# Start-up of the attention kernel reordered: weights loaded and split in per-block slices, biases packed into one load, bias-row work moved into the value-weight product, semaphores shared

A Trainium2 kernel in raw Bass, reviewed for correctness before it was run.

## The reference

~~~python
import numpy as np
import jax
import jax.numpy as jnp
def _softmax(x, axis=-1):
    return jax.nn.softmax(x, axis=axis)
def _gelu(x):
    return jax.nn.gelu(x, approximate=True)
def _silu(x):
    return jax.nn.silu(x)
def _sigmoid(x):
    return jax.nn.sigmoid(x)
def _layernorm(x, axis=-1, eps=1e-05):
    m = jnp.mean(x, axis=axis, keepdims=True)
    v = jnp.var(x, axis=axis, keepdims=True)
    return (x - m) / jnp.sqrt(v + eps)
def _scatter_add(tgt, idx, src, axis=0):
    return tgt.at[idx].add(src)
def _segment_sum(src, seg, n):
    return jax.ops.segment_sum(src, seg, n)
kernel_name = 'mk_adj_resnorm_d2_adj_r2_97ec63'
def setup_inputs(seed: int=0):
    np.random.seed(seed)
    _w = jnp.asarray
    def _rec_inputs():
        import jax
        import jax.numpy as jnp
        _gk = jax.random.key(seed)
        x = 7.22e-05 + 1 * jax.random.normal(jax.random.fold_in(_gk, 1), (4096, 512), jnp.float32)
        _w = (1.0 + jnp.arange(4096, dtype=jnp.float32)) ** (-0.5)
        _w = _w / _w.mean()
        _pij = jnp.clip(0.000488281 * _w[:, None] * _w[None, :], 0.0, 1.0)
        _a = jax.random.uniform(jax.random.fold_in(_gk, 2), (4096, 4096)) < _pij
        _af = _a.astype(jnp.float32)
        adj = _af
        return (x, adj)
    x, adj = _rec_inputs()
    def _L0_gnn_setup():
        import jax, jax.numpy as jnp
        import numpy as np
        N = 4096
        D = 512
        key = jax.random.key(seed)
        ks = jax.random.split(key, 13)
        w_scale = 1.0 / np.sqrt(D)
        inp = {'query': jax.random.normal(ks[0], (N, D), dtype=jnp.float32), 'key': jax.random.normal(ks[1], (N, D), dtype=jnp.float32), 'value': jax.random.normal(ks[2], (N, D), dtype=jnp.float32), 'adj_matrix': jax.random.randint(ks[3], (N, N), 0, 2).astype(jnp.float32), 'Wq': jax.random.normal(ks[4], (D, D), dtype=jnp.float32) * w_scale, 'bq': jax.random.normal(ks[5], (D,), dtype=jnp.float32) * 0.01, 'Wk': jax.random.normal(ks[6], (D, D), dtype=jnp.float32) * w_scale, 'bk': jax.random.normal(ks[7], (D,), dtype=jnp.float32) * 0.01, 'Wv': jax.random.normal(ks[8], (D, D), dtype=jnp.float32) * w_scale, 'bv': jax.random.normal(ks[9], (D,), dtype=jnp.float32) * 0.01, 'Wm': jax.random.normal(ks[10], (D, D), dtype=jnp.float32) * w_scale, 'bm': jax.random.normal(ks[11], (D,), dtype=jnp.float32) * 0.01}
        return inp
    _L0_gnn_all = _L0_gnn_setup()
    _L0_gnn_in = {k: v for k, v in _L0_gnn_all.items() if k in ('key', 'value', 'Wq', 'bq', 'Wk', 'bk', 'Wv', 'bv', 'Wm', 'bm')}
    del _L0_gnn_all
    def _L1_gnn_setup():
        import jax, jax.numpy as jnp
        import numpy as np
        N = 4096
        D_IN = 512
        D_OUT = 512
        key = jax.random.key(seed)
        k1, k2, k3, k4 = jax.random.split(key, 4)
        features = jax.random.normal(k1, (N, D_IN), dtype=jnp.float32)
        adj = jax.random.uniform(k2, (N, N), dtype=jnp.float32)
        W = jax.random.normal(k3, (D_OUT, D_IN), dtype=jnp.float32) * (1.0 / np.sqrt(D_IN))
        b = jax.random.normal(k4, (D_OUT,), dtype=jnp.float32) * 0.01
        return {'features': features, 'adj': adj, 'W': W, 'b': b}
    _L1_gnn_all = _L1_gnn_setup()
    _L1_gnn_in = {k: v for k, v in _L1_gnn_all.items() if k in ('W', 'b')}
    del _L1_gnn_all
    return {'x': x, 'adj': adj, 'L0_gnn_key': _L0_gnn_in['key'], 'L0_gnn_value': _L0_gnn_in['value'], 'L0_gnn_Wq': _L0_gnn_in['Wq'], 'L0_gnn_bq': _L0_gnn_in['bq'], 'L0_gnn_Wk': _L0_gnn_in['Wk'], 'L0_gnn_bk': _L0_gnn_in['bk'], 'L0_gnn_Wv': _L0_gnn_in['Wv'], 'L0_gnn_bv': _L0_gnn_in['bv'], 'L0_gnn_Wm': _L0_gnn_in['Wm'], 'L0_gnn_bm': _L0_gnn_in['bm'], 'L1_gnn_W': _L1_gnn_in['W'], 'L1_gnn_b': _L1_gnn_in['b']}
def reference(x, adj, L0_gnn_key, L0_gnn_value, L0_gnn_Wq, L0_gnn_bq, L0_gnn_Wk, L0_gnn_bk, L0_gnn_Wv, L0_gnn_bv, L0_gnn_Wm, L0_gnn_bm, L1_gnn_W, L1_gnn_b):
    import jax
    import jax.numpy as jnp
    def _L0_gnn_ref(query, key, value, adj_matrix, Wq, bq, Wk, bk, Wv, bv, Wm, bm):
        import jax, jax.numpy as jnp
        import numpy as np
        N = 4096
        D = 512
        q = query @ Wq.T + bq
        k = key @ Wk.T + bk
        v = value @ Wv.T + bv
        scale = q.shape[0] ** 0.5
        scores = jnp.einsum('nd,md->nm', q, k) / scale
        adj_scores = scores * adj_matrix
        adj_scores = jnp.where(jnp.abs(adj_scores) < 1e-05, -1000000000.0, adj_scores)
        prob = jax.nn.softmax(adj_scores, axis=-1)
        x = jnp.einsum('nm,md->nd', prob, v)
        return x @ Wm.T + bm
    def _L1_gnn_ref(features, adj, W, b):
        import jax, jax.numpy as jnp
        import numpy as np
        N = 4096
        D_IN = 512
        D_OUT = 512
        agg = adj @ features
        out = jnp.einsum('nd,od->no', agg, W) + b
        return jax.nn.relu(out)
    x = _layernorm(x + _L0_gnn_ref(x, L0_gnn_key, L0_gnn_value, adj, L0_gnn_Wq, L0_gnn_bq, L0_gnn_Wk, L0_gnn_bk, L0_gnn_Wv, L0_gnn_bv, L0_gnn_Wm, L0_gnn_bm), axis=-1)
    x = _layernorm(x + _L1_gnn_ref(x, adj, L1_gnn_W, L1_gnn_b), axis=-1)
    return x
_drawn_inputs = setup_inputs
def setup_inputs(seed=0):
    import zlib
    import numpy as np
    out = dict(_drawn_inputs(seed))
    spreads = {}
    factors = {'L0_gnn_bq': 59.846,
     'L0_gnn_bk': 64.0,
     'L0_gnn_bv': 4.564,
     'L0_gnn_bm': 4.379,
     'L1_gnn_b': 8.0}
    for name, (base, spread) in spreads.items():
        noise = np.random.default_rng([zlib.crc32(name.encode()), seed]).standard_normal(out[name].shape)
        drawn = base * np.exp(spread * noise) if base else spread * noise
        out[name] = jnp.asarray(drawn.astype(out[name].dtype))
    for name, factor in factors.items():
        out[name] = (out[name] * factor).astype(out[name].dtype)
    return out
~~~

## The kernel before

This version passed the check below.

Parts that the change does not touch are left out, as marked.

~~~python
import concourse.bass as bass
from concourse import mybir
from contextlib import ExitStack
fp32 = mybir.dt.float32
f32r = mybir.dt.float32r
fp16 = mybir.dt.float16
bf16 = mybir.dt.bfloat16
u32 = mybir.dt.uint32
ALU = mybir.AluOpType
ACT = mybir.ActivationFunctionType
AX = mybir.AxisListType
HI, LO = 0, 1
PASSES = ((HI, HI), (LO, HI), (HI, LO))
S_A, S_W, S_V, S_K, S_T, S_K2, S_V2, S_1 = 0, 3, 6, 10, 12, 13, 14, 15
S_X = (1, 2, 4, 5, 7, 8, 9, 11)
EXPONENT = 0x7F800000
TOP = 2.0 ** 14
P_SCALE = 2.0 ** 14
X_ROOT_UP, X_ROOT_DOWN = 2.0 ** -51, 2.0 ** 50
TOP_T = TOP / 2
X_BOUND = 2.0 ** 15
X_UP = 2.0 ** 9
Y_DOWN = 2.0 ** -20
ROOT_BITS = 0x7FFFFFFF
ROOT_S2 = -0.5 ** (1 / 3)
ROOT_S1 = (-ROOT_S2 / 2) ** (1 / 3)
ROOT_S0 = -(ROOT_S1 / 2) ** (1 / 3)
ROOT_SCALE = ROOT_S0 * 2.0 ** -65 / 1.4769
ROOT_STEPS = 9
def wait(eng, sem, value):
    if not isinstance(value, int) or value > 0:
        eng.wait_ge(sem, value)
def attention_then_aggregation(nc, x, x_t, adj, key_t0, key_t1, value, wq, bq, wk, bk, wv, bv, wm_t, bm, w1, b1, out):
    N, D = x.shape
    P = 128
    KD = D // P
    NT = N // P
    HALF = N // 2
    MT = HALF // P
    C = 512
    MC = HALF // C
    TC = C // P
    NG = N // C
    H = D // 2
    NP = NT // 2
    PT2 = NP // 2
    PLAIN = 2
    EARLY = 11
    PARTS = 4
    SCALE = 1.0 / float(N) ** 0.5
    EPS_SCORE = 1e-5
    MASKED = -1e9
    EPS_LN = 1e-5
    ctx = ExitStack()
    def sb(scope, name, shape, dt):
        return scope.enter_context(nc.sbuf_tensor(name, shape, dt))
    def sem(name):
        return ctx.enter_context(nc.semaphore(name))
    t_dram = nc.dram_tensor("t_dram", [NT, P, D], fp32).ap()
    vp_dram = nc.dram_tensor("vp_dram", [P, 2, MT, D], fp16).ap()
    o_dram = nc.dram_tensor("o_dram", [N, D], fp32).ap()
    adj_bf = nc.dram_tensor("adj_bf", [N, N], bf16).ap()
    x1_dram = nc.dram_tensor("x1_dram", [N, D], fp32).ap()
    yf_dram = nc.dram_tensor("yf_dram", [NT // 2, P, D], fp32).ap()
    ts_dram = nc.dram_tensor("ts_dram", [P, NT // 2, 4, 2, D // 2], fp16).ap()
    y_dram = nc.dram_tensor("y_dram", [NT, P, 2, D], fp16).ap()
    with ctx:
        ps = ctx.enter_context(nc.psum_tensor("ps", [P, 8, C], fp32))
# ... lines 69 to 130 left out
        with ExitStack() as second:
            Y = sb(second, "Y", [P, NT, 2, D], fp16)
# ... lines 133 to 149 left out
        AT = ((AT00, AT01), (AT10, AT11))
# ... lines 151 to 167 left out
        V = sb(body, "V", [P, 2, MT, D], fp16)
# ... lines 169 to 188 left out
        PT = sb(body, "PT", [P, 2, 2, MT, P], fp16)
# ... lines 190 to 202 left out
        UT = sb(body, "UT", [P, 2, 2, KD, P], fp16)
# ... lines 204 to 207 left out
        with ExitStack() as earlier:
            kv_chunk = sb(earlier, "kv_chunk", [P, TC, D], fp32)
        W1T = sb(body, "W1T", [P, 2, KD, KD, P], fp16)
        s_const, last_st = sem("ones_and_ident_made"), sem("last_results_stored")
        s_w = [sem("wq_wk_in%d" % e) for e in range(KD)]
        ch_in, vv_ld = s_w[0], s_w[1]
        s_wv, s_wm, s_bc, s_bm = sem("wv_in"), sem("wm_then_w1_in"), sem("bias_columns_in"), sem("bm_then_b1_in")
        s_wgh, s_wgp, s_bb = sem("wk_rows_weighed"), sem("wq_wm_rows_weighed"), sem("bq_bk_multiplied")
        s_whi, s_wlo = sem("raw_weights_hi"), sem("raw_weights_split")
        s_mhi, s_bsum = sem("wm_hi"), sem("bqbk_out")
        s_amm, s_araw, s_ahi, s_alo = sem("aq_made"), sem("aq_copied"), sem("aq_hi"), sem("aq_lo")
        s_rmm, s_rout, s_bqt = sem("bias_rows_made"), sem("bias_rows_out"), sem("bq_k_transposed")
        s_wmc = sem("wm_lo")
        s_vmm, s_vraw, s_vhi, s_vlo = sem("wvm_made"), sem("wvm_copied"), sem("wvm_hi"), sem("wvm_lo")
        s_bmm, s_bout = sem("bias_o_made"), sem("bias_o_out")
        s_mx, s_gsq, s_gtr, s_gm = sem("scale_columns"), sem("scale_square"), sem("scale_turned"), sem("scale_step")
        s_scaled, s_sig = sem("scale_made"), sem("score_scales_made")
        xr_in = [sem("rows_in%d" % j) for j in range(3)]
        x_sq, xt_hi, xt_lo, s_xa = sem("rows_squared"), sem("xt_hi"), sem("xt_lo"), sem("rows_scale_made")
        t_mm, t_ev = sem("t_mm"), sem("t_copied")
        t_st = [sem("t_st%d" % b) for b in range(2)]
        key_in = [sem("keys_then_y_in%d" % q) for q in range(MC)]
# ... lines 230 to 246 left out
        pl_in = [sem("probT_lo_in%d" % b) for b in range(2)]
        p_use, o_mm = sem("probT_used"), sem("output_made")
        u_ev, u_mg = sem("first_half_copied"), sem("halves_merged")
        o_st = [sem("output_stored%d" % b) for b in range(2)]
        kv_ld, b_hi, b_lo = sem("second_half_in"), sem("second_half_hi"), sem("second_half_lo")
        v1_st = sem("second_values_stored")
        vp_in = [sem("vp_in%d" % c) for c in range(MC)]
        m_step, m_w = sem("merge_step"), sem("merge_maximum_and_weights")
        u_hi, u_lo = sem("merged_hi"), sem("merged_lo")
        uh_in = [sem("mergedT_hi_in%d" % b) for b in range(2)]
        ul_in = [sem("mergedT_lo_in%d" % b) for b in range(2)]
        z_mm, s_z, xb = sem("z_made"), sem("z_out"), sem("bias_added")
        r_step = sem("row_deviation_step")
# ... lines 260 to 275 left out
        BT = 4
        BS, BU, BZ, BY = 0, 4, 6, 7
        def scale_bank(k):
            return k % 4
        SCALE_AT = {(0, 1): S_X[1], (0, 3): S_W, (2, 2): S_V, (5, 2): S_K}
# ... lines 281 to 286 left out
        MAXIMA_MADE = {S_A: 1, S_W: 2, S_V: 3, S_K: 4, S_T: 6, S_K2: 7, S_V2: 8, S_1: 9}
        MAXIMA, SPLIT = 4, NT // 2
        VALUE_HIGH = {2: (0,), 3: (1,), 4: (2,), 5: (3,)}
        VALUE_LOW = {3: (0,), 4: (1,), 5: (2,), 6: (3,)}
# ... lines 291 to 294 left out
        with nc.Block() as block:
            @block.sync
            def _(sp):
                for e in range(KD):
                    sp.dma_start(wa[:, e, :], wq[e * P:(e + 1) * P, :]).then_inc(s_w[e], 16)
                    sp.dma_start(wb[:, e, :], wk[e * P:(e + 1) * P, :]).then_inc(s_w[e], 16)
                with nc.allow_non_contiguous_dma(reason="three bias vectors, once"):
                    for n, b in enumerate((bq, bk, bv)):
                        sp.dma_start(bcol[:, n, :], b.rearrange("(k p) -> p k", p=P)).then_inc(s_bc, 16)
                def rows_in(G):
                    wait(sp, xt_lo, G - 2)
                    sp.dma_start(xraw[:, G % 3, :, :], x_t[G, :, :, :]).then_inc(xr_in[G % 3], 16)
                sp.dma_start(wd[:, :, :], wm_t.rearrange("(e p) o -> p e o", p=P)).then_inc(s_wm, 16)
                sp.dma_start(wc[:, :, :], wv.rearrange("(e p) d -> p e d", p=P)).then_inc(s_wv, 16)
                rows_in(0)
                sp.dma_start(bias_o[:, :], bm.rearrange("(a n) -> a n", a=1).to_broadcast([P, D])).then_inc(s_bm, 16)
                for G in range(1, NG):
                    rows_in(G)
                def load_t(g, n):
                    wait(sp, t_lo, g)
# ... lines 315 to 327 left out
                def turn_prob(g, b):
# ... lines 329 to 334 left out
                    sp.wait_ge(p_lo, g + 1)
                    sp.dma_start_transpose(PT[:, b, LO, :, :], Phl[:, b, LO, :]).then_inc(pl_in[b], 16)
                def store_first(g, n, b):
                    sp.wait_ge(u_ev, g + 1)
# ... lines 339 to 385 left out
                    for b in range(2):
                        first_step(2 * i + b, b, i, chunk=i - MAXIMA // 2)
                for g in range(MAXIMA + 2 * MC, SPLIT):
                    first_step(g, g % 2, g // 2)
                    if g == MAXIMA + 2 * MC:
                        sp.wait_ge(kv_mx, 4 * MC)
                        sp.dma_start(w1_raw[:, :, :], w1.rearrange("(o p) e -> p o e", p=P)).then_inc(s_wm, 16)
                load_key(0)
                load_value(0)
                for b in range(2):
                    first_step(SPLIT + b, b, SPLIT // 2, tile=b)
                with sp.Fori(SPLIT // 2 + 1, NT // 2 - 1) as i:
                    for b in range(2):
# ... lines 399 to 406 left out
                def load_second_values(c):
# ... lines 408 to 411 left out
                    sp.dma_start(V[:, :, c * TC:(c + 1) * TC, :], vp_dram[:, :, c * TC:(c + 1) * TC, :])\
                      .then_inc(vp_in[c], 16)
                def load_o(g, n, b):
                    wait(sp, u_lo, g - NT - 1)
# ... lines 416 to 419 left out
                def turn_x1(n):
# ... lines 421 to 427 left out
                    sp.wait_ge(x1_lo, n + 1)
                    sp.dma_start_transpose(x1T[:, LO, :, :], x1hl[:, LO, :]).then_inc(x1t_in, 16)
                def store_y(n):
                    sp.wait_ge(y_lo, n + 1)
# ... lines 432 to 512 left out
                FIRST = NP + TC
# ... lines 514 to 573 left out
            def _(pool):
                nc.gpsimd.memset(ident[:, :], 0.0).then_inc(s_const, 1)
                nc.gpsimd.memset(ones[:, :], 1.0).then_inc(s_const, 1)
                pool.wait_ge(s_const, 2)
                nc.gpsimd.affine_select(out=ident[:, :], in_=ident[:, :], compare_op=ALU.not_equal, fill=1.0,
                                        base=0, pattern=[[-1, P]], channel_multiplier=1).then_inc(s_const, 1)
                def load_values(q):
                    if q == 0:
                        pool.wait_ge(s_wlo, 2 * KD)
                        pool.wait_ge(s_wgh, KD)
                    elif q == 1:
                        pool.wait_ge(s_wlo, 2 * KD + 1)
                    elif q == 2:
                        pool.wait_ge(s_wmc, 1)
                        pool.wait_ge(s_wgp, 2 * KD - 1)
                    else:
                        pool.wait_ge(s_wlo, 2 * KD)
                        pool.wait_ge(s_wgp, 4 * KD - 2)
                    pool.dma_start(vraw[q][:, :, :], value[q * C:(q + 1) * C, :].rearrange("(k p) d -> p k d", p=P))\
                        .then_inc(v_in[q], 16)
                def load_keys(q):
                    pool.dma_start(keyn[:, q, :, :], key_t0[q, :, :, :]).then_inc(key_in[q], 16)
                def store_t(G):
                    b = G % 2
# ... lines 598 to 600 left out
                def weigh_rows(b, raw, done):
                    nc.gpsimd.tensor_scalar(weighed[:, b, :], raw[:, 0, :], bcol[:, b, 0:1], None, ALU.mult).then_inc(s_wgp, 1)
                    for e in range(1, KD):
                        pool.wait_ge(s_wgp, done + 2 * e - 1)
                        nc.gpsimd.tensor_scalar(product_row[:, :], raw[:, e, :], bcol[:, b, e:e + 1], None, ALU.mult)\
                            .then_inc(s_wgp, 1)
                        pool.wait_ge(s_wgp, done + 2 * e)
                        nc.gpsimd.tensor_tensor(weighed[:, b, :], weighed[:, b, :], product_row[:, :], ALU.add).then_inc(s_wgp, 1)
                pool.wait_ge(s_bc, 48)
                pool.wait_ge(s_wm, 16)
                weigh_rows(2, wd, 0)
                pool.wait_ge(s_wv, 16)
                for q in range(3):
                    load_values(q)
                load_keys(0)
                weigh_rows(1, wa, 2 * KD - 1)
                load_values(3)
                store_t(0)
# ... lines 619 to 674 left out
            def _(pe):
                def bias_row(bank, b):
                    return nc.tensor.matmul(ps[:, bank, :], ones[:, :], weighed[:, b, :], start=True, stop=True)
                def scale_turn(k, bank=None):
                    pe.wait_ge(s_gsq, turned(k))
                    nc.tensor.transpose(ps[:, scale_bank(k) if bank is None else bank, 0:P], gsq[:, :], ident[:, :]).then_inc(s_gtr, 1)
                for q, (u, w) in enumerate(PASSES):
                    if q == 0:
                        pe.wait_ge(s_whi, 2)
                    else:
                        pe.wait_ge(s_wlo, q)
                    for d in range(KD):
                        nc.tensor.matmul(ps[:, d, :], wq_s[:, u, 0, d * P:(d + 1) * P], wk_s[:, w, 0, :], start=(q == 0), stop=False)
                for e in range(1, KD):
                    pe.wait_ge(s_wlo, 2 * (e + 1))
                    for d in range(KD):
                        for q, (u, w) in enumerate(PASSES):
                            last = nc.tensor.matmul(ps[:, d, :], wq_s[:, u, e, d * P:(d + 1) * P], wk_s[:, w, e, :],
                                                    start=False, stop=(e == KD - 1 and q == 2))
                        if e == KD - 1:
                            last.then_inc(s_amm, 1)
                pe.wait_ge(s_const, 3)
                pe.wait_ge(s_wgh, KD)
                bias_row(4, 0).then_inc(s_rmm, 1)
                pe.wait_ge(s_bb, 1)
                nc.tensor.matmul(ps[:, 6, 0:KD], ones[:, :], bb[:, :], start=True, stop=True).then_inc(s_rmm, 1)
                pe.wait_ge(s_wmc, 1)
                pe.wait_ge(s_wlo, 2 * KD + 1)
                for d in range(KD):
                    pe.wait_ge(s_araw, d + 1)
                    for e in range(KD):
                        for q, (u, w) in enumerate(PASSES):
                            last = nc.tensor.matmul(ps[:, d, :], wv_s[:, u, e, d * P:(d + 1) * P], wmT_s[:, w, e, :],
                                                    start=(e == 0 and q == 0), stop=(e == KD - 1 and q == 2))
                        if (d, e) == (1, 0):
                            scale_turn(S_A, 7)
                        if (d, e) == (2, 0):
                            scale_turn(S_X[0], 7)
                        if (d, e) == (2, 2):
                            pe.wait_ge(s_rout, 1)
                            for k in range(KD):
                                turned_bias = nc.tensor.transpose(ps[:, 4, k * P:(k + 1) * P], xu0[:, k * P:(k + 1) * P], ident[:, :])
                            turned_bias.then_inc(s_bqt, 1)
                    last.then_inc(s_vmm, 1)
                def queries(G, e):
# ... lines 720 to 724 left out
                    if G == 0 and e == 2:
                        pe.wait_ge(s_rout, 3)
                        pe.wait_ge(s_wgp, 2 * KD - 1)
                        bias_row(1, 2).then_inc(s_bmm, 1)
                    if G == 1 and e == 2:
                        pe.wait_ge(s_wgp, 4 * KD - 2)
                        pe.wait_ge(s_scaled, S_W + 1)
                        bias_row(3, 1).then_inc(s_rmm, 1)
                    wait(pe, t_ev, KD * (G - 1) + e + 1)
                    n = 0
# ... lines 735 to 751 left out
                def scores(g, b, half):
                    pe.wait_ge(t_lo, g + 1)
                    KT = KT1 if half else KT0
# ... lines 755 to 766 left out
                def weigh(g, b, j):
# ... lines 768 to 772 left out
                        elif isinstance(g, int):
                            pe.wait_ge(u_ev, g - 1)
                    for m in range(MT):
                        if isinstance(g, int) and g == 0 and m == 0:
                            pe.wait_ge(v_lo, MC)
                        if isinstance(g, int) and g == NT and m % TC == 0:
                            pe.wait_ge(vp_in[m // TC], 16)
                        for q, (s, v) in enumerate(PASSES):
                            last = nc.tensor.matmul(ps[:, BU + b, :], PT[:, b, s, m, :], V[:, v, m, :],
                                                    start=(m == 0 and q == 0), stop=(m == MT - 1 and q == 2))
                        if m % TC == TC - 1:
                            last.then_inc(o_mm, 1) if m == MT - 1 else last.then_inc(p_use, 1)
                def weigh_first(g, b, j):
                    pe.wait_ge(u_ev, g - 1)
# ... lines 787 to 959 left out
            def _(act):
# ... lines 961 to 966 left out
                def rows_high(G):
                    act.wait_ge(s_scaled, S_X[G] + 1)
                    wait(act, t_mm, KD * (G - 1))
                    nc.scalar.activation(xT[:, G % 2, HI, :, :].rearrange("p k d -> p (k d)"),
                                         xraw[:, G % 3, :, :].rearrange("p k d -> p (k d)"),
                                         ACT.Copy, scale=up[:, S_X[G]:S_X[G] + 1]).then_inc(xt_hi, 1)
                for e in range(KD):
                    act.wait_ge(s_w[e], 32)
                    nc.scalar.activation(wq_s[:, HI, e, :], wa[:, e, :], ACT.Copy).then_inc(s_whi, 1)
                    nc.scalar.activation(wk_s[:, HI, e, :], wb[:, e, :], ACT.Copy).then_inc(s_whi, 1)
                act.wait_ge(s_wm, 16)
                nc.scalar.activation(wmT_s[:, HI, :, :].rearrange("p k d -> p (k d)"), wd[:, :, :].rearrange("p k d -> p (k d)"),
                                     ACT.Copy).then_inc(s_mhi, 1)
                act.wait_ge(s_wv, 16)
                nc.scalar.activation(wv_s[:, HI, :, :].rearrange("p k d -> p (k d)"), wc[:, :, :].rearrange("p k d -> p (k d)"),
                                     ACT.Copy).then_inc(s_whi, 1)
                for d in range(KD):
                    act.wait_ge(s_amm, d + 1)
                    nc.scalar.activation(araw[:, d, :], ps[:, d, :], ACT.Copy, scale=SCALE).then_inc(s_araw, 1)
                rows_squares(0)
                act.wait_ge(s_scaled, S_A + 1)
                nc.scalar.activation(Aq[:, HI, :, :].rearrange("p k d -> p (k d)"), araw[:, :, :].rearrange("p k d -> p (k d)"),
                                     ACT.Copy, scale=up[:, S_A:S_A + 1]).then_inc(s_ahi, 1)
                rows_high(0)
                def wvm_out(d):
                    act.wait_ge(s_vmm, d + 1)
                    nc.scalar.activation(wvm_raw[:, d, :], ps[:, d, :], ACT.Copy).then_inc(s_vraw, 1)
                for d in range(2):
                    wvm_out(d)
# ... lines 996 to 998 left out
                def t_out(G, e):
# ... lines 1000 to 1007 left out
                    nc.scalar.activation(tq[:, b, :, e * P:(e + 1) * P],
                                         ps[:, BT + e, :].rearrange("p (j n) -> p j n", n=P),
                                         ACT.Identity, bias=bq_k[:, e, :], scale=dxa[:, G:G + 1]).then_inc(t_ev, 1)
                def key_high(q):
                    act.wait_ge(key_in[q], 16)
                    act.wait_ge(v_lo, MC)
                    act.wait_ge(s_scaled, S_K + 1)
                    nc.scalar.activation(KT0[:, HI, :, q * C:(q + 1) * C], keyn[:, q, :, :],
                                         ACT.Copy, scale=up[:, S_K:S_K + 1]).then_inc(k_hi, 1)
                def value_high(q):
                    act.wait_ge(v_in[q], 16)
# ... lines 1019 to 1175 left out
                FIRST = NP + TC
# ... lines 1177 to 1186 left out
                def signed_high(m):
                    act.wait_ge(t_sub, 4 * (m + 1))
                    nc.scalar.activation((Ta, Tb)[m // PT2][:, m % PT2, :, HI, :], Tf[:, m % 2, :, :], ACT.Copy).then_inc(t_hi2, 1)
                weights(2 * NT - 1, 1)
                x1_high(NT - 3, 1)
# ... lines 1192 to 1204 left out
                def copy_first_product(q):
                    act.wait_ge(s_prod, 7 * q + 1)
                    if not isinstance(q, int) or q > 0:
                        act.wait_ge(c_step, 11 * (q - 1) + 3)
                    nc.scalar.activation(p1[:, :], ps[:, 0, :], ACT.Copy).then_inc(s_cp, 1)
                for q in range(2):
                    copy_first_product(q)
# ... lines 1212 to 1214 left out
            def _(dve):
                def raw_split(weight, raw, e, count):
                    dve.wait_ge(s_whi, count)
                    nc.vector.tensor_tensor(weight[:, LO, e, :], raw[:, e, :], weight[:, HI, e, :].bitcast(fp32),
                                            ALU.subtract).then_inc(s_wlo, 1)
                for e in range(KD):
                    raw_split(wq_s, wa, e, 2 * e + 1)
                    raw_split(wk_s, wb, e, 2 * e + 2)
                dve.wait_ge(s_bc, 48)
                nc.vector.tensor_tensor(bb[:, :], bcol[:, 0, :], bcol[:, 1, :], ALU.mult).then_inc(s_bb, 1)
                nc.vector.tensor_scalar(weighed[:, 0, :], wb[:, 0, :], bcol[:, 0, 0:1], None, ALU.mult).then_inc(s_wgh, 1)
                for e in range(1, KD):
                    dve.wait_ge(s_wgh, e)
                    nc.vector.scalar_tensor_tensor(out=weighed[:, 0, :], in0=wb[:, e, :], scalar=bcol[:, 0, e:e + 1],
                                                   in1=weighed[:, 0, :], op0=ALU.mult, op1=ALU.add).then_inc(s_wgh, 1)
                dve.wait_ge(s_mhi, 1)
                nc.vector.tensor_tensor(wmT_s[:, LO, :, :].rearrange("p k d -> p (k d)"), wd[:, :, :].rearrange("p k d -> p (k d)"),
                                        wmT_s[:, HI, :, :].rearrange("p k d -> p (k d)").bitcast(fp32),
                                        ALU.subtract).then_inc(s_wmc, 1)
                dve.wait_ge(s_whi, 2 * KD + 1)
                nc.vector.tensor_tensor(wv_s[:, LO, :, :].rearrange("p k d -> p (k d)"), wc[:, :, :].rearrange("p k d -> p (k d)"),
                                        wv_s[:, HI, :, :].rearrange("p k d -> p (k d)").bitcast(fp32),
                                        ALU.subtract).then_inc(s_wlo, 1)
                def chunk_maximum(count, src, column):
                    dve.wait_ge(count, 16)
                    nc.vector.tensor_reduce(mcol[:, column:column + 1], src.rearrange("p k d -> p (k d)"), AX.X, ALU.max,
                                            apply_absolute_value=True).then_inc(kv_mx, 1)
                def key_maximum(q):
                    chunk_maximum(key_in[q], keyn[:, q, :, :], q)
                def value_maximum(q):
                    chunk_maximum(v_in[q], vraw[q][:, :, :], MC + q)
                def scale_square(k, columns, ready, count):
                    dve.wait_ge(ready, count)
                    nc.vector.tensor_reduce(mx[:, k:k + 1], columns, AX.X, ALU.max, apply_absolute_value=True)\
                             .then_inc(s_mx, 1)
                    dve.wait_ge(s_mx, MAXIMA_MADE[k])
                    spread(mx[:, k:k + 1])
                def spread(column):
                    nc.vector.tensor_scalar(gsq[:, :], ones[:, :], column, 2.0 ** -30, ALU.mult, ALU.max).then_inc(s_gsq, 1)
                def rows_square(G):
                    dve.wait_ge(x_sq, G + 1)
                    spread(xsq[:, G:G + 1])
                def queries_scale():
                    dve.wait_ge(s_xa, NG)
                    nc.vector.tensor_reduce(mx[:, S_T:S_T + 1], dxa[:, :], AX.X, ALU.max).then_inc(s_mx, 1)
                    dve.wait_ge(s_mx, MAXIMA_MADE[S_T] - 1)
                    nc.vector.tensor_scalar(gm[:, S_T:S_T + 1], mx[:, S_T:S_T + 1], a_bound[:, 0:1], bqmax[:, 0:1],
                                            ALU.mult, ALU.max).then_inc(s_mx, 1)
                    dve.wait_ge(s_mx, MAXIMA_MADE[S_T])
                    powers(S_T, steps(S_T), TOP_T)
                def powers(k, done, top):
                    nc.vector.tensor_scalar(up[:, k:k + 1].bitcast(u32), gm[:, k:k + 1].bitcast(u32), EXPONENT, EXPONENT,
                                            ALU.bitwise_and, ALU.bitwise_xor).then_inc(s_gm, 1)
                    nc.vector.tensor_scalar(down[:, k:k + 1].bitcast(u32), gm[:, k:k + 1].bitcast(u32), EXPONENT, None,
                                            ALU.bitwise_and).then_inc(s_gm, 1)
                    dve.wait_ge(s_gm, done + 2)
                    nc.vector.tensor_scalar(down[:, k:k + 1], down[:, k:k + 1], 1.0 / top, None, ALU.mult)
                    nc.vector.tensor_scalar(up[:, k:k + 1], up[:, k:k + 1], top / 2, None, ALU.mult).then_inc(s_scaled, 1)
                def largest(k, bank=None):
                    dve.wait_ge(s_gtr, turned(k))
                    nc.vector.tensor_reduce(gm[:, k:k + 1], ps[:, scale_bank(k) if bank is None else bank, 0:P], AX.X, ALU.max)\
                             .then_inc(s_gm, 1)
# ... lines 1277 to 1280 left out
                def rows_scale(G, bank=None):
                    k = S_X[G]
                    largest(k, bank)
                    nc.vector.tensor_scalar(gm[:, k:k + 1].bitcast(u32), gm[:, k:k + 1].bitcast(u32), 1, ROOT_BITS,
                                            ALU.logical_shift_right, ALU.bitwise_xor).then_inc(s_gm, 1)
                    dve.wait_ge(s_gm, steps(k) + 2)
                    nc.vector.tensor_scalar(down[:, k:k + 1].bitcast(u32), gm[:, k:k + 1].bitcast(u32), EXPONENT, EXPONENT,
                                            ALU.bitwise_and, ALU.bitwise_xor).then_inc(s_gm, 1)
                    nc.vector.tensor_scalar(up[:, k:k + 1].bitcast(u32), gm[:, k:k + 1].bitcast(u32), EXPONENT, None,
                                            ALU.bitwise_and).then_inc(s_gm, 1)
                    dve.wait_ge(s_gm, steps(k) + 4)
                    nc.vector.tensor_scalar(up[:, k:k + 1], up[:, k:k + 1], X_ROOT_UP, None, ALU.mult).then_inc(s_scaled, 1)
                    nc.vector.tensor_scalar(dxa[:, G:G + 1], down[:, k:k + 1], down[:, S_A:S_A + 1], X_ROOT_DOWN,
                                            ALU.mult, ALU.mult).then_inc(s_xa, 1)
                def rows_low(G):
                    dve.wait_ge(xt_hi, G + 1)
                    nc.vector.scalar_tensor_tensor(out=xT[:, G % 2, LO, :, :].rearrange("p k d -> p (k d)"),
                                                   in0=xraw[:, G % 3, :, :].rearrange("p k d -> p (k d)"),
                                                   scalar=up[:, S_X[G]:S_X[G] + 1],
                                                   in1=xT[:, G % 2, HI, :, :].rearrange("p k d -> p (k d)"),
                                                   op0=ALU.mult, op1=ALU.subtract).then_inc(xt_lo, 1)
                def key_low(q):
                    dve.wait_ge(k_hi, q + 1)
                    nc.vector.scalar_tensor_tensor(out=KT0[:, LO, :, q * C:(q + 1) * C], in0=keyn[:, q, :, :],
                                                   scalar=up[:, S_K:S_K + 1], in1=KT0[:, HI, :, q * C:(q + 1) * C],
                                                   op0=ALU.mult, op1=ALU.subtract).then_inc(k_lo, 1)
                def value_low(q):
                    dve.wait_ge(v_hi, q + 1)
                    nc.vector.scalar_tensor_tensor(out=V[:, LO, q * TC:(q + 1) * TC, :].rearrange("p k d -> p (k d)"),
                                                   in0=vraw[q][:, :, :].rearrange("p k d -> p (k d)"),
                                                   scalar=up[:, S_V:S_V + 1],
                                                   in1=V[:, HI, q * TC:(q + 1) * TC, :].rearrange("p k d -> p (k d)"),
                                                   op0=ALU.mult, op1=ALU.subtract).then_inc(v_lo, 1)
                def t_low(g, b):
                    dve.wait_ge(t_hi, g + 1)
                    nc.vector.scalar_tensor_tensor(out=thl[:, b, LO, :], in0=t_in[:, :], scalar=up[:, S_T:S_T + 1],
                                                   in1=thl[:, b, HI, :], op0=ALU.mult, op1=ALU.subtract).then_inc(t_lo, 1)
                dve.wait_ge(s_const, 2)
                scale_square(S_A, araw[:, :, :].rearrange("p k d -> p (k d)"), s_araw, KD)
                dve.wait_ge(s_rmm, 1)
                nc.vector.tensor_scalar(xu0[:, :], ps[:, 4, :], SCALE, None, ALU.mult).then_inc(s_rout, 1)
                scale_made(S_A, 7)
                rows_square(0)
                rows_scale(0, 7)
                dve.wait_ge(s_ahi, 1)
                nc.vector.scalar_tensor_tensor(out=Aq[:, LO, :, :].rearrange("p k d -> p (k d)"),
                                               in0=araw[:, :, :].rearrange("p k d -> p (k d)"), scalar=up[:, S_A:S_A + 1],
                                               in1=Aq[:, HI, :, :].rearrange("p k d -> p (k d)"),
                                               op0=ALU.mult, op1=ALU.subtract).then_inc(s_alo, 1)
                dve.wait_ge(s_bqt, 1)
                nc.vector.tensor_copy(bq_k[:, :, :], ps[:, 4, :].rearrange("p (k n) -> p k n", n=P)[:, :, 0:1])\
                         .then_inc(s_rout, 1)
                rows_low(0)
                rows_square(1)
                dve.wait_ge(s_rmm, 2)
                nc.vector.tensor_scalar(bb[:, :], ps[:, 6, 0:KD], SCALE, None, ALU.mult).then_inc(s_rout, 1)
                dve.wait_ge(s_rout, 3)
                nc.vector.reduce_sum(bqbk[:, :], bb[:, :], AX.X).then_inc(s_bsum, 1)
                nc.vector.tensor_reduce(bqmax[:, :], xu0[:, :], AX.X, ALU.max, apply_absolute_value=True).then_inc(s_bsum, 1)
                dve.wait_ge(s_scaled, S_A + 1)
                nc.vector.tensor_scalar(a_bound[:, :], gm[:, S_A:S_A + 1], up[:, S_A:S_A + 1], X_BOUND * D, ALU.mult, ALU.mult)\
                         .then_inc(s_bsum, 1)
                value_maximum(0)
                dve.wait_ge(s_bsum, 3)
                for G in range(NG):
                    if G + 1 < NG:
                        rows_scale(G + 1)
                    if G == 0:
                        scale_square(S_W, wvm_raw[:, :, :].rearrange("p k d -> p (k d)"), s_vraw, KD)
                        dve.wait_ge(s_bmm, 1)
                        dve.wait_ge(s_bm, 16)
                        nc.vector.tensor_tensor(bias_o[:, :], ps[:, 1, :], bias_o[:, :], ALU.add).then_inc(s_bout, 1)
                    if G == 2:
                        value_maximum(3)
                        scale_square(S_V, mcol[:, MC:2 * MC], kv_mx, MC)
                        dve.wait_ge(s_vhi, 1)
                        nc.vector.scalar_tensor_tensor(out=Wvm[:, LO, :, :].rearrange("p k d -> p (k d)"),
                                                       in0=wvm_raw[:, :, :].rearrange("p k d -> p (k d)"),
                                                       scalar=up[:, S_W:S_W + 1],
                                                       in1=Wvm[:, HI, :, :].rearrange("p k d -> p (k d)"),
                                                       op0=ALU.mult, op1=ALU.subtract).then_inc(s_vlo, 1)
                    if G == 5:
                        scale_square(S_K, mcol[:, 0:MC], kv_mx, 2 * MC)
# ... lines 1364 to 1571 left out
                AHEAD = 2
# ... lines 1573 to 1682 left out
                with dve.Fori(SPLIT // 2 + 1, NT // 2 - 1) as i:
                    for b in range(2):
                        first_step(2 * i + b, b, i, True, tile=2 * i + b - SPLIT)
                first_step(NT - 2, 0, NT // 2 - 1, True, tile=MT - 2)
                first_step(NT - 1, 1, NT // 2 - 1, False, tile=MT - 1)
                second_step(0, 0, NT // 2, False, False, False, True)
                dve.wait_ge(s_wm, 32)
                nc.vector.tensor_reduce(mcol[:, 0:1], w1_raw[:, :, :].rearrange("p k d -> p (k d)"), AX.X, ALU.max,
                                        apply_absolute_value=True).then_inc(w_mx, 1)
                scale_square(S_1, mcol[:, 0:1], w_mx, 1)
                second_step(1, 1, NT // 2, True, False, False, True)
                scale_made(S_1, BY)
                dve.wait_ge(s_scaled, S_1 + 1)
# ... lines 1696 to 1698 left out
                nc.vector.scalar_tensor_tensor(out=w1hl[:, LO, :, :].rearrange("p k d -> p (k d)"),
                                               in0=w1_raw[:, :, :].rearrange("p k d -> p (k d)"), scalar=up[:, S_1:S_1 + 1],
                                               in1=w1hl[:, HI, :, :].rearrange("p k d -> p (k d)"),
                                               op0=ALU.mult, op1=ALU.subtract).then_inc(w_lo, 1)
                second_step(3, 1, NT // 2 + 1, True, True, False, True)
                for b in range(2):
                    second_step(4 + b, b, NT // 2 + 2, True, True, True, True)
                FIRST = NP + TC
# ... lines 1707 to 1930 left out
def kernel(**inputs):
# ... lines 1932 to 1935 left out
        n, d = a.shape
        return a.reshape(n // rows, rows, d // 128, 128).transpose(0, 3, 2, 1)
    x, key = inputs["x"], inputs["L0_gnn_key"]
    half = key.shape[0] // 2
    laid_out = [("x", x), ("x_t", blocks(x, 512)), ("adj", inputs["adj"]),
                ("key_t0", blocks(key[:half], 512)), ("key_t1", blocks(key[half:], 128))]
    for name in ("value", "Wq", "bq", "Wk", "bk", "Wv", "bv"):
        laid_out.append((name, inputs["L0_gnn_" + name]))
    laid_out += [("wm_t", inputs["L0_gnn_Wm"].T), ("bm", inputs["L0_gnn_bm"]), ("W", inputs["L1_gnn_W"]), ("b", inputs["L1_gnn_b"])]
    nc = _bacc.Bacc("TRN2", target_bir_lowering=False, num_devices=1)
    arrays, args = {}, []
    for name, a in laid_out:
        a = _np.ascontiguousarray(a)
        arrays["in_" + name] = a
        args.append(nc.dram_tensor("in_" + name, a.shape, mybir.dt.from_np(a.dtype), kind="ExternalInput").ap())
    args.append(nc.dram_tensor("out_0", (4096, 512), fp32, kind="ExternalOutput").ap())
# ... lines 1952 to 1955 left out
~~~

## The change

The change shortens the prologue: in the Wv·Wm product TensorE now waits for the split of each 128-row block of Wm and Wv as it reaches that block, instead of for the whole weights. Wm and Wv are loaded, rounded and split block by block, the three biases arrive in one contiguous transfer laid out on the host, and the maximum of Aq is taken slice by slice as the slices are copied out. The weighting of Wk's rows by bq and the two small bias matmuls leave the critical path and are interleaved with the product. The four new load semaphores are used again later for the second half of the values, so the semaphore total does not grow.

~~~diff
--- before.py
+++ after.py
@@ -29,9 +29,9 @@
 ROOT_STEPS = 9
 def wait(eng, sem, value):
     if not isinstance(value, int) or value > 0:
         eng.wait_ge(sem, value)
-def attention_then_aggregation(nc, x, x_t, adj, key_t0, key_t1, value, wq, bq, wk, bk, wv, bv, wm_t, bm, w1, b1, out):
+def attention_then_aggregation(nc, x, x_t, adj, key_t0, key_t1, value, wq, wk, wv, biases, wm_t, bm, w1, b1, out):
     N, D = x.shape
     P = 128
     KD = D // P
     NT = N // P
@@ -210,18 +210,19 @@
         W1T = sb(body, "W1T", [P, 2, KD, KD, P], fp16)
         s_const, last_st = sem("ones_and_ident_made"), sem("last_results_stored")
         s_w = [sem("wq_wk_in%d" % e) for e in range(KD)]
         ch_in, vv_ld = s_w[0], s_w[1]
-        s_wv, s_wm, s_bc, s_bm = sem("wv_in"), sem("wm_then_w1_in"), sem("bias_columns_in"), sem("bm_then_b1_in")
+        s_bc, s_bm, s_w1 = sem("bias_columns_in"), sem("bm_then_b1_in"), sem("w1_in")
+        s_wvm = [sem("wm_wv_then_vp_in%d" % e) for e in range(KD)]
         s_wgh, s_wgp, s_bb = sem("wk_rows_weighed"), sem("wq_wm_rows_weighed"), sem("bq_bk_multiplied")
         s_whi, s_wlo = sem("raw_weights_hi"), sem("raw_weights_split")
         s_mhi, s_bsum = sem("wm_hi"), sem("bqbk_out")
         s_amm, s_araw, s_ahi, s_alo = sem("aq_made"), sem("aq_copied"), sem("aq_hi"), sem("aq_lo")
         s_rmm, s_rout, s_bqt = sem("bias_rows_made"), sem("bias_rows_out"), sem("bq_k_transposed")
         s_wmc = sem("wm_lo")
         s_vmm, s_vraw, s_vhi, s_vlo = sem("wvm_made"), sem("wvm_copied"), sem("wvm_hi"), sem("wvm_lo")
         s_bmm, s_bout = sem("bias_o_made"), sem("bias_o_out")
-        s_mx, s_gsq, s_gtr, s_gm = sem("scale_columns"), sem("scale_square"), sem("scale_turned"), sem("scale_step")
+        s_amx, s_mx, s_gsq, s_gtr, s_gm = sem("aq_maxima"), sem("scale_columns"), sem("scale_square"), sem("scale_turned"), sem("scale_step")
         s_scaled, s_sig = sem("scale_made"), sem("score_scales_made")
         xr_in = [sem("rows_in%d" % j) for j in range(3)]
         x_sq, xt_hi, xt_lo, s_xa = sem("rows_squared"), sem("xt_hi"), sem("xt_lo"), sem("rows_scale_made")
         t_mm, t_ev = sem("t_mm"), sem("t_copied")
@@ -249,9 +250,9 @@
         u_ev, u_mg = sem("first_half_copied"), sem("halves_merged")
         o_st = [sem("output_stored%d" % b) for b in range(2)]
         kv_ld, b_hi, b_lo = sem("second_half_in"), sem("second_half_hi"), sem("second_half_lo")
         v1_st = sem("second_values_stored")
-        vp_in = [sem("vp_in%d" % c) for c in range(MC)]
+        vp_in = s_wvm
         m_step, m_w = sem("merge_step"), sem("merge_maximum_and_weights")
         u_hi, u_lo = sem("merged_hi"), sem("merged_lo")
         uh_in = [sem("mergedT_hi_in%d" % b) for b in range(2)]
         ul_in = [sem("mergedT_lo_in%d" % b) for b in range(2)]
@@ -297,16 +298,15 @@
             def _(sp):
                 for e in range(KD):
                     sp.dma_start(wa[:, e, :], wq[e * P:(e + 1) * P, :]).then_inc(s_w[e], 16)
                     sp.dma_start(wb[:, e, :], wk[e * P:(e + 1) * P, :]).then_inc(s_w[e], 16)
-                with nc.allow_non_contiguous_dma(reason="three bias vectors, once"):
-                    for n, b in enumerate((bq, bk, bv)):
-                        sp.dma_start(bcol[:, n, :], b.rearrange("(k p) -> p k", p=P)).then_inc(s_bc, 16)
+                sp.dma_start(bcol[:, :, :], biases[:, :, :]).then_inc(s_bc, 16)
+                for e in range(KD):
+                    sp.dma_start(wd[:, e, :], wm_t[e * P:(e + 1) * P, :]).then_inc(s_wvm[e], 16)
+                    sp.dma_start(wc[:, e, :], wv[e * P:(e + 1) * P, :]).then_inc(s_wvm[e], 16)
                 def rows_in(G):
                     wait(sp, xt_lo, G - 2)
                     sp.dma_start(xraw[:, G % 3, :, :], x_t[G, :, :, :]).then_inc(xr_in[G % 3], 16)
-                sp.dma_start(wd[:, :, :], wm_t.rearrange("(e p) o -> p e o", p=P)).then_inc(s_wm, 16)
-                sp.dma_start(wc[:, :, :], wv.rearrange("(e p) d -> p e d", p=P)).then_inc(s_wv, 16)
                 rows_in(0)
                 sp.dma_start(bias_o[:, :], bm.rearrange("(a n) -> a n", a=1).to_broadcast([P, D])).then_inc(s_bm, 16)
                 for G in range(1, NG):
                     rows_in(G)
@@ -388,9 +388,9 @@
                 for g in range(MAXIMA + 2 * MC, SPLIT):
                     first_step(g, g % 2, g // 2)
                     if g == MAXIMA + 2 * MC:
                         sp.wait_ge(kv_mx, 4 * MC)
-                        sp.dma_start(w1_raw[:, :, :], w1.rearrange("(o p) e -> p o e", p=P)).then_inc(s_wm, 16)
+                        sp.dma_start(w1_raw[:, :, :], w1.rearrange("(o p) e -> p o e", p=P)).then_inc(s_w1, 16)
                 load_key(0)
                 load_value(0)
                 for b in range(2):
                     first_step(SPLIT + b, b, SPLIT // 2, tile=b)
@@ -581,11 +581,11 @@
                     if q == 0:
                         pool.wait_ge(s_wlo, 2 * KD)
                         pool.wait_ge(s_wgh, KD)
                     elif q == 1:
-                        pool.wait_ge(s_wlo, 2 * KD + 1)
+                        pool.wait_ge(s_wlo, 3 * KD)
                     elif q == 2:
-                        pool.wait_ge(s_wmc, 1)
+                        pool.wait_ge(s_wmc, KD)
                         pool.wait_ge(s_wgp, 2 * KD - 1)
                     else:
                         pool.wait_ge(s_wlo, 2 * KD)
                         pool.wait_ge(s_wgp, 4 * KD - 2)
@@ -605,12 +605,12 @@
                         nc.gpsimd.tensor_scalar(product_row[:, :], raw[:, e, :], bcol[:, b, e:e + 1], None, ALU.mult)\
                             .then_inc(s_wgp, 1)
                         pool.wait_ge(s_wgp, done + 2 * e)
                         nc.gpsimd.tensor_tensor(weighed[:, b, :], weighed[:, b, :], product_row[:, :], ALU.add).then_inc(s_wgp, 1)
-                pool.wait_ge(s_bc, 48)
-                pool.wait_ge(s_wm, 16)
+                pool.wait_ge(s_bc, 16)
+                pool.wait_ge(s_wmc, KD)
+                pool.wait_ge(s_wlo, 3 * KD)
                 weigh_rows(2, wd, 0)
-                pool.wait_ge(s_wv, 16)
                 for q in range(3):
                     load_values(q)
                 load_keys(0)
                 weigh_rows(1, wa, 2 * KD - 1)
@@ -693,25 +693,27 @@
                                                     start=False, stop=(e == KD - 1 and q == 2))
                         if e == KD - 1:
                             last.then_inc(s_amm, 1)
                 pe.wait_ge(s_const, 3)
-                pe.wait_ge(s_wgh, KD)
-                bias_row(4, 0).then_inc(s_rmm, 1)
-                pe.wait_ge(s_bb, 1)
-                nc.tensor.matmul(ps[:, 6, 0:KD], ones[:, :], bb[:, :], start=True, stop=True).then_inc(s_rmm, 1)
-                pe.wait_ge(s_wmc, 1)
-                pe.wait_ge(s_wlo, 2 * KD + 1)
                 for d in range(KD):
                     pe.wait_ge(s_araw, d + 1)
                     for e in range(KD):
+                        if d == 0:
+                            pe.wait_ge(s_wmc, e + 1)
+                            pe.wait_ge(s_wlo, 2 * KD + e + 1)
                         for q, (u, w) in enumerate(PASSES):
                             last = nc.tensor.matmul(ps[:, d, :], wv_s[:, u, e, d * P:(d + 1) * P], wmT_s[:, w, e, :],
                                                     start=(e == 0 and q == 0), stop=(e == KD - 1 and q == 2))
-                        if (d, e) == (1, 0):
+                        if (d, e) == (0, 3):
                             scale_turn(S_A, 7)
+                        if (d, e) == (1, 3):
+                            scale_turn(S_X[0], 7)
                         if (d, e) == (2, 0):
-                            scale_turn(S_X[0], 7)
-                        if (d, e) == (2, 2):
+                            pe.wait_ge(s_wgh, KD)
+                            bias_row(4, 0).then_inc(s_rmm, 1)
+                            pe.wait_ge(s_bb, 1)
+                            nc.tensor.matmul(ps[:, 6, 0:KD], ones[:, :], bb[:, :], start=True, stop=True).then_inc(s_rmm, 1)
+                        if (d, e) == (3, 0):
                             pe.wait_ge(s_rout, 1)
                             for k in range(KD):
                                 turned_bias = nc.tensor.transpose(ps[:, 4, k * P:(k + 1) * P], xu0[:, k * P:(k + 1) * P], ident[:, :])
                             turned_bias.then_inc(s_bqt, 1)
@@ -775,9 +777,9 @@
                     for m in range(MT):
                         if isinstance(g, int) and g == 0 and m == 0:
                             pe.wait_ge(v_lo, MC)
                         if isinstance(g, int) and g == NT and m % TC == 0:
-                            pe.wait_ge(vp_in[m // TC], 16)
+                            pe.wait_ge(vp_in[m // TC], 32 + 16)
                         for q, (s, v) in enumerate(PASSES):
                             last = nc.tensor.matmul(ps[:, BU + b, :], PT[:, b, s, m, :], V[:, v, m, :],
                                                     start=(m == 0 and q == 0), stop=(m == MT - 1 and q == 2))
                         if m % TC == TC - 1:
@@ -973,14 +975,12 @@
                 for e in range(KD):
                     act.wait_ge(s_w[e], 32)
                     nc.scalar.activation(wq_s[:, HI, e, :], wa[:, e, :], ACT.Copy).then_inc(s_whi, 1)
                     nc.scalar.activation(wk_s[:, HI, e, :], wb[:, e, :], ACT.Copy).then_inc(s_whi, 1)
-                act.wait_ge(s_wm, 16)
-                nc.scalar.activation(wmT_s[:, HI, :, :].rearrange("p k d -> p (k d)"), wd[:, :, :].rearrange("p k d -> p (k d)"),
-                                     ACT.Copy).then_inc(s_mhi, 1)
-                act.wait_ge(s_wv, 16)
-                nc.scalar.activation(wv_s[:, HI, :, :].rearrange("p k d -> p (k d)"), wc[:, :, :].rearrange("p k d -> p (k d)"),
-                                     ACT.Copy).then_inc(s_whi, 1)
+                for e in range(KD):
+                    act.wait_ge(s_wvm[e], 32)
+                    nc.scalar.activation(wmT_s[:, HI, e, :], wd[:, e, :], ACT.Copy).then_inc(s_mhi, 1)
+                    nc.scalar.activation(wv_s[:, HI, e, :], wc[:, e, :], ACT.Copy).then_inc(s_whi, 1)
                 for d in range(KD):
                     act.wait_ge(s_amm, d + 1)
                     nc.scalar.activation(araw[:, d, :], ps[:, d, :], ACT.Copy, scale=SCALE).then_inc(s_araw, 1)
                 rows_squares(0)
@@ -1219,23 +1219,22 @@
                                             ALU.subtract).then_inc(s_wlo, 1)
                 for e in range(KD):
                     raw_split(wq_s, wa, e, 2 * e + 1)
                     raw_split(wk_s, wb, e, 2 * e + 2)
-                dve.wait_ge(s_bc, 48)
+                dve.wait_ge(s_bc, 16)
                 nc.vector.tensor_tensor(bb[:, :], bcol[:, 0, :], bcol[:, 1, :], ALU.mult).then_inc(s_bb, 1)
-                nc.vector.tensor_scalar(weighed[:, 0, :], wb[:, 0, :], bcol[:, 0, 0:1], None, ALU.mult).then_inc(s_wgh, 1)
-                for e in range(1, KD):
-                    dve.wait_ge(s_wgh, e)
-                    nc.vector.scalar_tensor_tensor(out=weighed[:, 0, :], in0=wb[:, e, :], scalar=bcol[:, 0, e:e + 1],
-                                                   in1=weighed[:, 0, :], op0=ALU.mult, op1=ALU.add).then_inc(s_wgh, 1)
-                dve.wait_ge(s_mhi, 1)
-                nc.vector.tensor_tensor(wmT_s[:, LO, :, :].rearrange("p k d -> p (k d)"), wd[:, :, :].rearrange("p k d -> p (k d)"),
-                                        wmT_s[:, HI, :, :].rearrange("p k d -> p (k d)").bitcast(fp32),
-                                        ALU.subtract).then_inc(s_wmc, 1)
-                dve.wait_ge(s_whi, 2 * KD + 1)
-                nc.vector.tensor_tensor(wv_s[:, LO, :, :].rearrange("p k d -> p (k d)"), wc[:, :, :].rearrange("p k d -> p (k d)"),
-                                        wv_s[:, HI, :, :].rearrange("p k d -> p (k d)").bitcast(fp32),
-                                        ALU.subtract).then_inc(s_wlo, 1)
+                for e in range(KD):
+                    dve.wait_ge(s_mhi, e + 1)
+                    nc.vector.tensor_tensor(wmT_s[:, LO, e, :], wd[:, e, :], wmT_s[:, HI, e, :].bitcast(fp32),
+                                            ALU.subtract).then_inc(s_wmc, 1)
+                    raw_split(wv_s, wc, e, 2 * KD + e + 1)
+                def weigh_row(e):
+                    if e == 0:
+                        nc.vector.tensor_scalar(weighed[:, 0, :], wb[:, 0, :], bcol[:, 0, 0:1], None, ALU.mult).then_inc(s_wgh, 1)
+                    else:
+                        dve.wait_ge(s_wgh, e)
+                        nc.vector.scalar_tensor_tensor(out=weighed[:, 0, :], in0=wb[:, e, :], scalar=bcol[:, 0, e:e + 1],
+                                                       in1=weighed[:, 0, :], op0=ALU.mult, op1=ALU.add).then_inc(s_wgh, 1)
                 def chunk_maximum(count, src, column):
                     dve.wait_ge(count, 16)
                     nc.vector.tensor_reduce(mcol[:, column:column + 1], src.rearrange("p k d -> p (k d)"), AX.X, ALU.max,
                                             apply_absolute_value=True).then_inc(kv_mx, 1)
@@ -1315,14 +1314,22 @@
                     dve.wait_ge(t_hi, g + 1)
                     nc.vector.scalar_tensor_tensor(out=thl[:, b, LO, :], in0=t_in[:, :], scalar=up[:, S_T:S_T + 1],
                                                    in1=thl[:, b, HI, :], op0=ALU.mult, op1=ALU.subtract).then_inc(t_lo, 1)
                 dve.wait_ge(s_const, 2)
-                scale_square(S_A, araw[:, :, :].rearrange("p k d -> p (k d)"), s_araw, KD)
+                for d in range(KD):
+                    dve.wait_ge(s_araw, d + 1)
+                    nc.vector.tensor_reduce(mcol[:, 2 * MC + d:2 * MC + d + 1], araw[:, d, :], AX.X, ALU.max,
+                                            apply_absolute_value=True).then_inc(s_amx, 1)
+                scale_square(S_A, mcol[:, 2 * MC:2 * MC + KD], s_amx, KD)
+                for e in range(2):
+                    weigh_row(e)
+                scale_made(S_A, 7)
+                rows_square(0)
+                for e in range(2, KD):
+                    weigh_row(e)
+                rows_scale(0, 7)
                 dve.wait_ge(s_rmm, 1)
                 nc.vector.tensor_scalar(xu0[:, :], ps[:, 4, :], SCALE, None, ALU.mult).then_inc(s_rout, 1)
-                scale_made(S_A, 7)
-                rows_square(0)
-                rows_scale(0, 7)
                 dve.wait_ge(s_ahi, 1)
                 nc.vector.scalar_tensor_tensor(out=Aq[:, LO, :, :].rearrange("p k d -> p (k d)"),
                                                in0=araw[:, :, :].rearrange("p k d -> p (k d)"), scalar=up[:, S_A:S_A + 1],
                                                in1=Aq[:, HI, :, :].rearrange("p k d -> p (k d)"),
@@ -1685,9 +1692,9 @@
                         first_step(2 * i + b, b, i, True, tile=2 * i + b - SPLIT)
                 first_step(NT - 2, 0, NT // 2 - 1, True, tile=MT - 2)
                 first_step(NT - 1, 1, NT // 2 - 1, False, tile=MT - 1)
                 second_step(0, 0, NT // 2, False, False, False, True)
-                dve.wait_ge(s_wm, 32)
+                dve.wait_ge(s_w1, 16)
                 nc.vector.tensor_reduce(mcol[:, 0:1], w1_raw[:, :, :].rearrange("p k d -> p (k d)"), AX.X, ALU.max,
                                         apply_absolute_value=True).then_inc(w_mx, 1)
                 scale_square(S_1, mcol[:, 0:1], w_mx, 1)
                 second_step(1, 1, NT // 2, True, False, False, True)
@@ -1938,10 +1945,11 @@
     x, key = inputs["x"], inputs["L0_gnn_key"]
     half = key.shape[0] // 2
     laid_out = [("x", x), ("x_t", blocks(x, 512)), ("adj", inputs["adj"]),
                 ("key_t0", blocks(key[:half], 512)), ("key_t1", blocks(key[half:], 128))]
-    for name in ("value", "Wq", "bq", "Wk", "bk", "Wv", "bv"):
+    for name in ("value", "Wq", "Wk", "Wv"):
         laid_out.append((name, inputs["L0_gnn_" + name]))
+    laid_out.append(("biases", _np.stack([inputs["L0_gnn_" + b].reshape(-1, 128).T for b in ("bq", "bk", "bv")], axis=1)))
     laid_out += [("wm_t", inputs["L0_gnn_Wm"].T), ("bm", inputs["L0_gnn_bm"]), ("W", inputs["L1_gnn_W"]), ("b", inputs["L1_gnn_b"])]
     nc = _bacc.Bacc("TRN2", target_bir_lowering=False, num_devices=1)
     arrays, args = {}, []
     for name, a in laid_out:
~~~

## The check

The check is the build for the chip, then a run in the instruction-level simulator with its race detector on. The run must end, and the outputs must be finite and agree with the reference within bounds. The ways it can end:

A. it passes
B. a data race: two accesses to the same memory (SBUF, PSUM or DRAM) that nothing orders, a PSUM bank conflict among them
C. a semaphore race: a wait that different increments can meet, or an increment or clear that is not ordered with a wait and can change what the wait sees
D. deadlock or hang: instructions wait on each other for ever, whether the build finds the cycle, the simulator stops, or the run times out
E. NaN or inf turns up in an output or on the way
F. wrong values: finite, but they differ from the reference by more than the check allows
G. a read of memory that was never written or still holds another tile's data, or an access out of bounds
H. the build refuses the kernel: no space, an operand or instruction that the hardware rules do not allow, or a check of the builder such as low-precision accumulation
I. the chip stops the program with an error

## The review, before the run

**Arguments and layout.** The host order `value, Wq, Wk, Wv, biases, wm_t, bm, W, b` matches the new signature. Each bias becomes `reshape(-1,128).T`, i.e. [128,4]. Stacking on axis 1 gives [128,3,4] with element (p,n,k) = b_n[128k+p], which is what the old `"(k p) -> p k"` loads produced. One DMA gives 16, and both visible waits on `s_bc` are now 16.

**`s_wvm[e]`.** The two loads add 16 each and ACT waits for 32, so neither load alone can satisfy it. The third increment comes from `load_second_values`, and PE waits for `32 + 16`. KD = MC = 4, so the alias lines up. That DMA is issued far downstream of ACT's wait, so it cannot stand in for a missing first load. `s_w[0]` and `s_w[1]` are already reused this way.

**Split counts.** `s_whi` reaches 8, then 9..12, and `raw_split(wv_s, wc, e, 2 * KD + e + 1)` matches. `s_wlo` ends at 12 = 3·KD and `s_wmc` at 4. At d = 0, PE waits `e + 1` and `2 * KD + e + 1` before reading block e. Both HI halves are covered through DVE's own waits.

**Overwritten raw weights.** `wb` is now read later, but `load_values(0)` still waits `s_wgh, KD`. `wc` waits `3 * KD`, while `wd` waits `s_wmc, KD` and `s_wgp`. Pool's read of `wd` follows `s_wmc, KD`, which implies all four loads landed.

**Cycle hunt.**
- PE (0,3) needs `gsq` for S_A. That needs all four `s_araw`, which depend on the finished Aq product and, through ACT's earlier waits on `s_wvm[e]`, on the Wm and Wv loads, which SP issues without a wait.
- DVE then does `weigh_row` 0–1, `scale_made(S_A, 7)` (released by (0,3)), `rows_square(0)` and `weigh_row` 2–3. It waits at `rows_scale(0, 7)`, released by (1,3).
- PE (2,0) needs `s_wgh` = 4, already issued before that wait.
- DVE then takes `s_rmm` 1 and gives `s_rout` 1, and (3,0) consumes it and gives `s_bqt`.
- ACT's `rows_high(0)` and `wvm_out` follow without a back edge.

**PSUM.**
- Bank 7 is rewritten for S_X[0] only after the `s_gsq` that follows DVE's read.
- Bank 4 goes from bias row to `xu0` to transposes to `bq_k`, chained by `s_rmm`, `s_rout`, `s_bqt`. The next user, `queries(0, 0)`, must already have been ordered after the `bq_k` copy, whose place before `rows_low(0)` is unchanged.
- Bank 6 is guarded by `s_rout, 3`.
- Banks 0–3 keep `s_araw` and `s_vmm`. `last.then_inc(s_vmm, 1)` is now attached after a turn has been emitted for d = 0 and 1, but `last` is still the final matmul of its bank.

**Scale bookkeeping.** The order S_A, S_X[0], S_X[1] is kept, so `turned` and `steps` should hold. `scale_square(S_A, ...)` still adds one to `s_mx`, as `MAXIMA_MADE[S_A]` = 1 requires. DVE waits `s_amx, KD` before reading the four partial maxima, and a maximum of maxima is exact.

**Bias buffers.** `bb` is overwritten only after `s_rmm, 2`. `weighed[:, 0, :]` is complete at `s_wgh` = 4, and each accumulation waits for the one before.

**W1.** The load and its only visible wait both moved to `s_w1` at 16. Any leftover `s_wm` in unseen code would be a name error.

**Least trusted place.** `mcol[:, 2 * MC + d:2 * MC + d + 1]` uses columns 8..11 and the allocation is not shown. The first-half maxima fill only 0..7. The `kv_mx, 4 * MC` count suggests 16 columns, and the diff leaves the allocation alone. An eight-column buffer would be refused or read out of bounds. Next comes any unseen wait on `vp_in` still at 16, which would pass too early.

Numerics are unchanged: same products, same passes, same scales.

Chances: A 83, B 4, C 3, D 3, E 1, F 2, G 1, H 3, I 0.

Forecast: A

## The result

The version passed the check. It also gave the right result on a Trainium2 chip.

## Which parts matter

Each of these was run through the same check:

- the change without its part at lines 697 to 713 (from `pe.wait_ge(s_wgh, KD)`) of the kernel before: deadlocked ("DeadlockException: Deadlock detected! / simulate(): machine quiescent with 29 timeline(s) still parked — deadlock: /   core 0 I-1383: parked on SemWait { wait: SyncWait { sync_type: semaphore, id: 113, ant_name: Some("wk_rows_weighed"), wait_mode: sem_ge_imm, wait_value: Some(4), wait_reg: None }, receive_overhead_ns: 8 }")

## Why

**The one run that decides something.** The part taken out restores the old PE order around the Wv·Wm product and keeps the new DVE order. It deadlocked, with a wait on "wk_rows_weighed" for 4 still parked.

- On PE in that mixture, `pe.wait_ge(s_wgh, KD)` stands before the whole `d` loop. `scale_turn(S_A, 7)` comes later, at the old `(d, e) == (1, 0)`.
- On DVE, `weigh_row` runs for e = 0 and 1, then `scale_made(S_A, 7)` comes, and only after it `for e in range(2, KD)`. So `s_wgh` stands at 2.
- PE waits for rows 2 and 3, which DVE issues after `scale_made`. DVE waits there for the turn, which PE issues after its own wait.

The tool text names only the `s_wgh` wait. DVE's end of the cycle is read from the code order and from `largest`, which waits on `s_gtr`; the body of `scale_made` is left out and is taken to call it.

**Why the full change does not lock.** The handshakes stand in the same order on both engines:

| PE | DVE |
|---|---|
| (0,3) turn of S_A | maxima, `weigh_row` 0–1, `scale_made(S_A, 7)` |
| (1,3) turn of S_X[0] | `rows_square(0)`, `weigh_row` 2–3, `rows_scale(0, 7)` |
| (2,0) `bias_row(4, 0)`, needs `s_wgh` 4 | wait for `s_rmm` 1, then `xu0`, giving `s_rout` 1 |
| (3,0) bias turns, need `s_rout` 1 | wait for `s_bqt`, then `bq_k` |

In the table, each PE wait needs from DVE only work that stands before DVE's next wait on PE. ACT adds no back edge. `rows_high(0)` waits for the scale that (1,3) releases, and PE's product loop waits on `s_araw`, all four of which ACT gives before that. Moving the (3,0) turns ahead of (1,3) would close another cycle, because `s_rout` 1 follows `rows_scale(0, 7)`; not run.

**Split weights.** `s_wlo` is 8 after Wq and Wk. Block e of Wv brings it to 8 + e + 1, which is PE's `2 * KD + e + 1`. Keeping the old `s_wmc` 1 and `s_wlo` 9 would cover block 0 only, leaving blocks 1 to 3 unordered against their splits. That was not run on its own. The mixture restored these weak waits but parked at the `s_wgh` wait before them, so it says nothing about them.

**Shared load semaphores.** Each `s_wvm[e]` gets 16 from `wd` and 16 from `wc`, and ACT waits for 32. The Trainium skill's "DMA: Bandwidth & Descriptors" warns that a partial count on a semaphore shared by two DMAs does not tell which data landed. 32 is the full sum, so both have. The later load of second-half values makes 48, and PE waits for `32 + 16`. A wait left at 16 would already be met from the prologue and order nothing; not run.

**Late readers of raw weights.** The weighing of `wb` now comes after `scale_square(S_A, ...)`: rows 0 and 1 before `scale_made(S_A, 7)`, rows 2 and 3 after it. `load_values(0)` still waits `s_wgh, KD`, so the rows are read before that load goes out. The loads for q = 1 and q = 2 wait for `3 * KD` and `s_wmc, KD`, the new totals. Pool has already waited for both totals before `weigh_rows(2, wd, 0)`, which stands ahead of these loads, so the new counts inside `load_values` repeat that order rather than add to it.

**Maxima and biases.** `s_amx, KD` orders the four partial maxima before the reduction over them, and a maximum of maxima is exact. The host stack puts b_n[128k+p] at (p, n, k), as the three rearranged loads did. The passing build and run settle that columns 8..11 of `mcol` are usable.

**Not settled.** No run isolates the semaphore reuse, the new counts or the bias packing.

## On a chip

The version gave the right result on a Trainium2 chip, so nothing is left open for that run. In general a dependent pair of VectorE instructions should not be left to program order: the Trainium skill's "VectorE: DVE Perf Modes" reports stale same-engine reads without a semaphore. In the rewritten `weigh_row` the accumulations have one, `dve.wait_ge(s_wgh, e)`.

## The review in hindsight

The forecast of A was right. The step that decided it is the cycle hunt, above all "PE (2,0) needs `s_wgh` = 4, already issued before that wait". It laid PE's four hand-over points against DVE's order, and the deadlock of the mixed version shows that the place of the `s_wgh` wait against the S_A turn matters; the other points were not tested apart. The least trusted place, columns 8..11 of `mcol`, turned out to be no fault. No real flaw was found in the argument. It could have added that the DVE reorder is unsafe with the old PE order, which follows from the same list.

## What to carry to other kernels

When work moves between two in-order engines, list the waits and signals of both in code order and check that no wait's producer stands behind a wait for something the first engine issues only after its own wait, following the edges through other engines too. A reorder on one side may need the matching reorder on the other: here the new DVE order with the old PE order deadlocked. When two DMAs in flight together share a semaphore, wait for the full sum of their increments, since a partial count does not say which bytes have landed, and check that no further increment of that semaphore can stand in for one of them.
